# A change to a kernel

A Trainium2 kernel in raw Bass. Each change is traced through the code before it is run; then its result is given, and at the end why.

## The inputs

From the reference program:

~~~python
kernel_name = 'mk_seq_postln_d1_jaxref_r4_5ff36b'
~~~

The reference program's inputs, by name, type and shape:

~~~text
L0_attn_x: float32 [8, 512, 256]
L0_attn_W_disp: float32 [256, 256]
L0_attn_W_val: float32 [256, 256]
L0_attn_rel_pos_emb: float32 [64, 16]
L0_attn_strain_fused_w: float32 [32, 16]
L0_attn_strain_fused_b: float32 [32]
L0_attn_pos_proj_w: float32 [16, 16]
L0_attn_bond_out_w: float32 [1, 16]
L0_attn_damage_out_w: float32 [1, 16]
L0_attn_damage_out_b: float32 [1]
L0_attn_c_proj_w: float32 [256, 256]
L0_ffn_W1: float32 [1024, 256]
L0_ffn_b1: float32 [1024]
L0_ffn_W2: float32 [256, 1024]
L0_ffn_b2: float32 [256]
~~~

## The kernel

This version passes the check below. Parts that the changes do not touch are left out, as marked.

~~~python
import concourse.bass as bass
from concourse import mybir
from concourse.alu_op_type import AluOpType as ALU
from contextlib import ExitStack
ACT = mybir.ActivationFunctionType
AX_X = mybir.AxisListType.X
F32 = mybir.dt.float32
P = 128
B, T, C = 8, 512, 256
NH, HS, BD = 16, 16, 16
W = 64
FF = 4 * C
# ... lines 13 to 15 left out
CC = C // P
TB = T // P
KB = T // W
MS = W // 4
SLOTS = 8
BAND = 2 * W
# ... lines 22 to 27 stand in the diff
def on_vector(w):
    return sum(1 for v in range(w) if v not in POOL_SLOTS)
def on_pool(w):
    return w - on_vector(w)
ND, NP_ = on_vector(W), on_pool(W)
def gelu_groups():
    groups, w = [], 0
    while w < W:
        pair = w not in POOL_SLOTS and w % 4 < 3 and w + 1 not in POOL_SLOTS
# ... lines 37 to 41 left out
def gelus_through(w):
    return sum(1 for first, _ in GELUS if first <= w)
def first_token(w):
    return W - 4 - 4 * (w // 4)
def post_ln_block(nc, xT, x_rows, w_disp, w_valT, relT, strain_wT, strain_b, pos_wT, bond_w, damage_w,
                  damage_b, c_projT, w1T, b1, w2T, b2, out):
    scratch = nc.dram_tensor("band_scratch", (KB, W, NH * BAND), F32, kind="Internal").ap()
    with ExitStack() as ctx:
        def sb(name, *shape):
            return ctx.enter_context(nc.sbuf_tensor(name, list(shape), F32))
        def sem(name):
            return ctx.enter_context(nc.semaphore(name))
        ring = sb("ring", P, SLOTS, HG, T)
        G = sb("G", P, HG, W + T)
        xg = sb("xg", P, CC, T)
        xv = sb("xv", P, CC, W + T)
        lg_sb = sb("lg_sb", P, 2, T)
        L = sb("L", P, TB * HG, 2, W, HPG)
        E_ = sb("E_", P, TB, NH, W)
# ... lines 61 to 63 left out
        o_sb = sb("o_sb", P, 2, C)
        oT_sb = sb("oT_sb", P, 2, CC, P)
        xt = sb("xt", P, TB, C)
        x1T = sb("x1T", P, CC, HALF)
        hT = sb("hT", P, FC, HALF)
        mx = sb("mx", P, TB * NH)
        rden = sb("rden", P, 2, NH)
        stats = sb("stats", P, 2 * TB, 6)
        mv = sb("mv", P, 2 * TB, 2)
        ve = sb("ve", P, 2 * TB)
        rstd = sb("rstd", P, 2 * TB)
        minus_half = sb("minus_half", P, 1)
        Wc = sb("Wc", P, CC, HG, P)
        wv = sb("wv", P, CC, C)
        cp = sb("cp", P, CC, C)
        w1 = sb("w1", P, CC, FF)
        w2 = sb("w2", P, FC, C)
# ... lines 81 to 83 left out
        mask = sb("mask", P, W)
        posb = sb("posb", P, W)
# ... lines 86 to 88 left out
        b2_sb = sb("b2_sb", P, C)
# ... lines 90 to 93 left out
        rel = ring[0:16, 1, 2, 0:W]
        wtmp = hT[:].rearrange("p a b -> p (a b)")
        def ps(name):
            return ctx.enter_context(nc.psum_tensor(name, [P, 512], F32))
        lg_ps = [ps("lg_ps0"), ps("lg_ps1")]
        lt_ps = ps("lt_ps")
# ... lines 100 to 106 stand in the diff
        tern_step, tern_done = sem("tern_step"), sem("tern_done")
        scratch_zero = sem("scratch_zero")
        xg_in, xv_in, xt_in = sem("xg_in"), sem("xv_in"), sem("xt_in")
        g_full, g_evac = sem("g_full"), sem("g_evac")
        diff_dve, diff_pool = sem("diff_dve"), sem("diff_pool")
        gelu_done, slot_used = sem("gelu_done"), sem("slot_used")
        lg_evac = sem("lg_evac")
# ... lines 114 to 120 stand in the diff
        v_full, v_evac = sem("v_full"), sem("v_evac")
        ot_full, ot_evac = sem("ot_full"), sem("ot_evac")
        cp_full, sum_done, stat_done = sem("cp_full"), sem("sum_done"), sem("stat_done")
        aggr_done, ve_done, rstd_done = sem("aggr_done"), sem("ve_done"), sem("rstd_done")
        norm_done = sem("norm_done")
        xt_full, xt_evac, b2_added = sem("xt_full"), sem("xt_evac"), sem("b2_added")
        h_full, h_gelu = sem("h_full"), sem("h_gelu")
        f2_full = sem("f2_full")
        stored = sem("stored")
        def wait(eng, s, n):
# ... lines 131 to 142 stand in the diff
            def load(dst, src, s):
                sp.dma_start(dst, src).then_inc(s, 16)
            load(wd, w_disp.rearrange("(g p) c -> p g c", p=64), loads_a)
            load(xg[:], xT[0].rearrange("(c p) t -> p c t", p=P), xg_in)
            load(rel, relT, loads_a)
            sp.wait_ge(zeros_done, 1)
            for h in range(HPG):
                load(bdiag[16 * h:16 * h + 16, 32 * h:32 * h + 32], strain_wT, loads_a)
                load(ppw[:, h, 0:16], pos_wT, loads_a)
                load(sbias[32 * h:32 * h + 32, :], strain_b.rearrange("(f a) -> f a", a=1), loads_a)
                for kind, src in ((0, bond_w), (1, damage_w)):
                    row = 32 * h + 16 * kind
                    dst = bass.AP(tensor=wlog[:].tensor, offset=row * 128 + 16 * kind + h, ap=[[128, 16], [36, 4], [1, 1]])
                    with nc.allow_non_contiguous_dma(reason="64 weights, once"):
                        load(dst, bass.AP(tensor=src.tensor, offset=0, ap=[[1, 16], [0, 4], [1, 1]]), loads_a)
            load(dbias[:, 0:1], damage_b.partition_broadcast(P), loads_b)
            load(b2_sb[:], b2.partition_broadcast(P), loads_b)
            load(b1_sb[:], b1, loads_b)
            load(wv[:], w_valT.rearrange("(c p) n -> p c n", p=P), loads_b)
            load(cp[:], c_projT.rearrange("(c p) n -> p c n", p=P), loads_b)
            load(w1[:], w1T.rearrange("(c p) n -> p c n", p=P), loads_c)
            load(w2[:], w2T.rearrange("(c p) n -> p c n", p=P), loads_c)
            sp.wait_ge(zeros_done, 2)
            ez = E_[:, :, :, :].rearrange("p a b c -> p (a b c)")
# ... lines 167 to 200 stand in the diff
        def _(act):
            act.wait_ge(loads_b, 80)
            nc.scalar.mul(dbias[:, 1:2], dbias[:, 0:1], 0.5).then_inc(prep_done, 1)
            act.wait_ge(loads_c, 32)
            nc.scalar.activation(wtmp, w1[:].rearrange("p a b -> p (a b)"), ACT.Abs,
                                 accum_out=tern[:, 0:1]).then_inc(tern_sum, 1)
# ... lines 207 to 215 stand in the diff
                        wait(act, diff_pool, NP_ * j + on_pool(w + n))
                        nc.scalar.activation(v, v, ACT.Gelu, bias=posb[:, w:w + 1]).then_inc(gelu_done, 1)
                    else:
# ... lines 219 to 254 stand in the diff
        def strain_operands(w):
            k, lo = W - 1 - w, first_token(w)
            return ring[:, w % SLOTS, :, lo:T], G[:, :, W + lo - k:W + T - k], G[:, :, W + lo:W + T]
        @block.gpsimd
        def _(pool):
            nc.gpsimd.memset(ones[:], 1.0).then_inc(tern_step, 1)
            pool.wait_ge(tern_step, 1)
            nc.gpsimd.affine_select(out=ident[:], in_=ones[:], pattern=[[-1, P]], compare_op=ALU.is_equal, fill=0.0,
                                    base=0, channel_multiplier=1).then_inc(prep_done, 1)
            nc.gpsimd.memset(mask[:], 0.0).then_inc(tern_step, 1)
            pool.wait_ge(tern_step, 2)
            nc.gpsimd.affine_select(out=mask[:], in_=mask[:], pattern=[[1, W]], compare_op=ALU.is_ge, fill=MASKED,
                                    base=1 - W, channel_multiplier=1).then_inc(prep_done, 1)
# ... lines 268 to 312 stand in the diff
            for z in (ring[0:64, 1, 0, 0:P], ring[0:16, 1, 1, 0:P], wlog[:]):
                ins = nc.vector.memset(z, 0.0)
            ins.then_inc(zeros_done, 1)
            nc.vector.memset(E_[:], 0.0).then_inc(zeros_done, 1)
            for z in (G[:, :, 0:W], xv[:, :, 0:W], lg_ps[0][:], lg_ps[1][:]):
                ins = nc.vector.memset(z, 0.0)
            ins.then_inc(zeros_done, 1)
            dve.wait_ge(wc_made, 1)
            for c in range(CC):
                ins = nc.vector.tensor_copy(Wc[:, c, :, :].rearrange("p g n -> p (g n)"), ms_ps[c][:])
            ins.then_inc(wc_made, 1)
            dve.wait_ge(pos_made, 1)
            nc.vector.tensor_scalar(posb[:], lt_ps[:, 0:W], sbias[:, 0:1], None, ALU.add).then_inc(pos_made, 1)
            def ternary():
                def step(ins):
                    steps[0] += 1
                    ins.then_inc(tern_step, 1)
# ... lines 330 to 332 left out
                step(nc.vector.tensor_scalar(tern[:, 2:4], o_ps[:, 0:2], 1.0 / (FF * C), 1e-8, ALU.mult, ALU.max))
                step(nc.vector.reciprocal(tern[:, 4:6], tern[:, 2:4]))
                for n, wt in enumerate((w1, w2)):
                    v = wt[:].rearrange("p a b -> p (a b)")
                    r = wtmp
                    step(nc.vector.tensor_scalar(r, v, tern[:, 4 + n:5 + n], MAGIC, ALU.mult, ALU.add))
                    step(nc.vector.tensor_scalar(r, r, MAGIC, 1.0, ALU.subtract, ALU.min))
                    step(nc.vector.scalar_tensor_tensor(out=r, in0=r, scalar=-1.0, in1=v, op0=ALU.max, op1=ALU.subtract))
                    step(nc.vector.tensor_tensor(v, v, r, ALU.add))
                nc.vector.tensor_copy(tern[:, 6:7], tern[:, 4:5]).then_inc(tern_done, 1)
            def g_copy(j):
                for hg in range(HG):
                    wait(dve, g_full, 4 * j + hg + 1)
                    if hg == 0:
                        wait(dve, diff_pool, NP_ * j)
                        wait(dve, diff_dve, ND * j)
# ... lines 349 to 354 stand in the diff
                                               op1=ALU.subtract).then_inc(diff_dve, 1)
            def logits_out(j, m):
                wait(dve, slot_used, 64 * j + 4 * m + 4)
                wait(dve, lt_full, 16 * j + m - 1)
                nc.vector.tensor_copy(lg_sb[:, m % 2, :], lg_ps[m % 2][:]).then_inc(lg_evac, 1)
            def logits_turned(j, m):
                wait(dve, lt_full, 16 * j + m + 1)
                if m == 0:
                    wait(dve, logit_done, 1 * j)
                nc.vector.tensor_copy(L[:, :, :, 4 * m:4 * m + 4, :].rearrange("p g y w h -> p g y (w h)"),
                                      lt_ps[:].rearrange("p (g y r) -> p g y r", g=TB * HG, y=2)).then_inc(lt_evac, 1)
# ... lines 366 to 489 stand in the diff
            pe.wait_ge(loads_a, 16 * (2 + 5 * HPG))
            pe.wait_ge(zeros_done, 3)
            for c in range(CC):
                for hg in range(HG):
                    ins = nc.tensor.matmul(ms_ps[c][:, hg * P:(hg + 1) * P], wd[:, hg, c * P:(c + 1) * P], bdiag,
                                           start=True, stop=True)
            ins.then_inc(wc_made, 1)
            nc.tensor.matmul(lt_ps[:, 0:W], ppw.rearrange("p h f -> p (h f)"), rel, start=True,
                             stop=True).then_inc(pos_made, 1)
            pe.wait_ge(wc_made, 2)
            def project_g(j, hg):
                if hg == 0:
                    wait(pe, xg_in, 16 * j + 16)
                    wait(pe, pt_evac, 16 * j - 16)
# ... lines 504 to 510 stand in the diff
            def slot_logits(j, w):
                wait(pe, gelu_done, NG * j + gelus_through(w))
                m, s = w // 4, w % 4
                if s == 0:
                    wait(pe, lg_evac, 16 * j + m - 1)
                lo = first_token(w)
                for hg in range(HG):
                    ins = nc.tensor.matmul(lg_ps[m % 2][32 * hg:32 * hg + 32, lo:T], wlog[:, s, :],
                                           ring[:, w % SLOTS, hg, lo:T], start=(s == 0), stop=(s == 3))
                ins.then_inc(slot_used, 1)
            def turn_logits(j, m):
                wait(pe, lg_evac, 16 * j + m + 1)
                wait(pe, lt_evac, 16 * j + m)
                for tb in range(TB):
                    ins = nc.tensor.transpose(lt_ps[:, tb * P:(tb + 1) * P], lg_sb[:, m % 2, tb * P:(tb + 1) * P], ident[:])
# ... lines 526 to 536 stand in the diff
                        ins = nc.tensor.matmul(ms_ps[n % 2][:, i * C:(i + 1) * C], xv[:, c, W * kb:W * kb + P],
# ... lines 538 to 558 stand in the diff
                        ins = nc.tensor.matmul(o_ps[64 * half:64 * half + 64, col:col + VW],
                                               pt_sb[:, n % 2, h, 64 * half:64 * half + 64],
# ... lines 561 to 655 stand in the diff
            for hg in range(HG):
                project_g(0, hg)
            pe.wait_ge(prep_done, 5)
            pe.wait_ge(loads_b, 80)
            batches(pe, body)
def kernel(**inputs):
# ... lines 662 to 689 left out
    result = nc.dram_tensor("out_0", (B, T, C), F32, kind="ExternalOutput").ap()
# ... lines 691 to 693 left out
~~~

## The check

Each version is built for the chip and then run in the instruction-level simulator with its race detector on. The run must end, and the outputs must be finite and agree with the reference within bounds. A version can fail by a data race, a semaphore race, a deadlock, NaN or inf, wrong values, a read of memory that it has not written, or a refusal by the build. The simulator fills memory that was never written with NaN and refuses most reads of bytes that still belong to an earlier tile.

## Change 1, to the kernel above

~~~diff
--- before.py
+++ after.py
@@ -22,6 +22,11 @@
 VW = HS + 1
 FC = FF // P
 HALF = 2 * P
+LEAD = 6
+TANH, COMBINE, MASK, MAXIMUM, EXP = 5, 7, 9, 10, 15
+VALUES = 9
+BANDS = 21
+TURN0, HIDDEN0, FEED0, TURN1, NEXT_G, HIDDEN1, FEED1 = 46, 48, 54, 57, 54, 60, 65
 MAGIC = 1.5 * 2.0 ** 23
 MASKED = -1e30
 POOL_SLOTS = frozenset(w for w in range(W) if w % 8 in (2, 4, 7))
@@ -100,7 +105,7 @@
         pt_ps = [ps("pt_ps0"), ps("pt_ps1")]
         o_ps = ps("o_ps")
         ms_ps = [ps("ms_ps0"), ps("ms_ps1")]
-        g_ps = [pt_ps[0], pt_ps[1], o_ps, pt_ps[0]]
+        g_ps = [pt_ps[0], pt_ps[1], o_ps, ms_ps[1]]
         loads_a, loads_b, loads_c = sem("loads_a"), sem("loads_b"), sem("loads_c")
         zeros_done, prep_done = sem("zeros_done"), sem("prep_done")
         wc_made, pos_made, tern_sum, tern_tot = sem("wc_made"), sem("pos_made"), sem("tern_sum"), sem("tern_tot")
@@ -114,7 +119,7 @@
         lt_full, lt_evac = sem("lt_full"), sem("lt_evac")
         tanh_done, logit_done, masked = sem("tanh_done"), sem("logit_done"), sem("masked")
         max_done, sub_done, exp_done = sem("max_done"), sem("sub_done"), sem("exp_done")
-        skew_out = sem("skew_out")
+        skew_out = [sem(f"skew_out{i}") for i in range(TB)]
         band_in = [sem(f"band_in{i}") for i in range(4)]
         pt_full, pt_evac, pv_done = sem("pt_full"), sem("pt_evac"), sem("pv_done")
         den_done, o_norm = sem("den_done"), sem("o_norm")
@@ -131,12 +136,19 @@
             if not isinstance(n, int) or n > 0:
                 eng.wait_ge(s, n)
         def batches(eng, body):
-            body(0, main=True, post=False, ahead=True)
-            body(1, main=True, post=True, ahead=True)
+            body(0, main=True, post=False, late=False, ahead=True)
+            body(1, main=True, post=True, late=False, ahead=True)
             with eng.Fori(2, B - 1) as j:
-                body(j, main=True, post=True, ahead=True)
-            body(B - 1, main=True, post=True, ahead=False)
-            body(B, main=False, post=True, ahead=False)
+                body(j, main=True, post=True, late=True, ahead=True)
+            body(B - 1, main=True, post=True, late=True, ahead=False)
+            body(B, main=False, post=True, late=True, ahead=False)
+            body(B + 1, main=False, post=False, late=True, ahead=False)
+        def due(j, step, at, post, late):
+            if post and step == at:
+                return j - 1
+            if late and step == at - W:
+                return j - 2
+            return None
         block = ctx.enter_context(nc.Block())
         @block.sync
         def _(sp):
@@ -167,34 +179,39 @@
             zdst = scratch.rearrange("k r n -> (k r) n").rearrange("(a p) n -> p a n", p=P)
             for a in range(2):
                 sp.dma_start(zdst[:, 2 * a:2 * a + 2, :], ez.rearrange("p (a n) -> p a n", a=2)).then_inc(scratch_zero, 16)
-            def body(j, main, post, ahead):
+            def body(j, main, post, late, ahead):
                 if ahead:
                     wait(sp, g_full, 4 * j + 4)
                     load(xg[:], xT[bass.ds(j + 1, 1)].rearrange("a (c p) t -> p (a c) t", p=P), xg_in)
-                if not post:
+                if not (post or late):
                     sp.wait_ge(scratch_zero, 32)
                 if post:
                     wait(sp, v_full, 4 * j - 4)
                     load(xv[:, :, W:W + T], xT[bass.ds(j - 1, 1)].rearrange("a (c p) t -> p (a c) t", p=P), xv_in)
+                if late:
+                    wait(sp, norm_done, 8 * j - 8)
+                    load(out[bass.ds(j - 2, 1)].rearrange("a (n p) c -> p (a n) c", p=P), xt[:], stored)
+                if post:
                     wait(sp, stored, 16 * j - 16)
                     load(xt[:], x_rows[bass.ds(j - 1, 1)].rearrange("a (n p) c -> p (a n) c", p=P), xt_in)
-                    wait(sp, exp_done, 1 * j)
+                    sp.wait_ge(scratch_zero, 32)
                     wait(sp, pv_done, 16 * j - 16)
                     for tb in range(TB):
+                        wait(sp, exp_done, 4 * j - 4 + tb + 1)
                         for half in range(2):
                             src = E_[64 * half:64 * half + 64, tb, :, :]
                             dst = bass.AP(tensor=scratch.tensor, offset=(2 * tb + half) * W * NH * BAND + 1,
                                           ap=[[NH * BAND + 1, W], [BAND, NH], [1, W]])
-                            sp.dma_start(dst, src).then_inc(skew_out, 16)
-                    wait(sp, skew_out, 128 * j)
+                            sp.dma_start(dst, src).then_inc(skew_out[tb], 16)
                     for n in range(TB * HG):
                         tb, hg = n // HG, n % HG
+                        if hg == 0:
+                            sp.wait_ge(scratch_zero, 32)
+                            wait(sp, skew_out[tb], 32 * j)
                         wait(sp, pt_full, 16 * j - 16 + max(n - 3, 0))
                         src = scratch[2 * tb:2 * tb + 2, :, hg * HPG * BAND:(hg + 1) * HPG * BAND]
                         load(band[:, n % 4, :, :].rearrange("p h n -> p (h n)"),
                              src.rearrange("k r n -> (k r) n"), band_in[n % 4])
-                    wait(sp, norm_done, 8 * j)
-                    load(out[bass.ds(j - 1, 1)].rearrange("a (n p) c -> p (a n) c", p=P), xt[:], stored)
             batches(sp, body)
             sp.wait_ge(stored, 16 * B)
         @block.scalar
@@ -207,9 +224,9 @@
             act.wait_ge(tern_sum, 1)
             nc.scalar.activation(wtmp, w2[:].rearrange("p a b -> p (a b)"), ACT.Abs,
                                  accum_out=tern[:, 1:2]).then_inc(tern_sum, 1)
-            def gelus(j, first, last):
+            def gelu(j, step):
                 for w, n in GELUS:
-                    if not first <= w < last:
+                    if w != step:
                         continue
                     v = ring[:, w % SLOTS:w % SLOTS + n, :, first_token(w):T].rearrange("p s g t -> p (s g) t")
                     if w in POOL_SLOTS:
@@ -219,36 +236,33 @@
                         wait(act, diff_dve, ND * j + on_vector(w + n))
                         nc.scalar.activation(v, v, ACT.Gelu).then_inc(gelu_done, 1)
             def hidden_gelu(j, n):
-                wait(act, h_full, 8 * j - 8 + n + 1)
-                if n >= 4:
-                    wait(act, f2_full, 4 * j - 4 + 2)
-                elif n == 0:
-                    wait(act, f2_full, 4 * j - 4)
+                wait(act, h_full, 8 * j + n + 1)
+                if n == 4:
+                    wait(act, f2_full, 4 * j + 2)
+                if n == 0:
+                    wait(act, f2_full, 4 * j)
                 for i in range(2):
                     f = 2 * (n % 4) + i
-                    ins = nc.scalar.activation(hT[:, f, :], ms_ps[(n + 1 + n // 4) % 2][:, i * HALF:(i + 1) * HALF],
+                    ins = nc.scalar.activation(hT[:, f, :], ms_ps[(n + 1) % 2][:, i * HALF:(i + 1) * HALF],
                                                ACT.Gelu, bias=b1_sb[:, f:f + 1])
                 ins.then_inc(h_gelu, 1)
-            def body(j, main, post, ahead):
-                for m in range(MS):
-                    if post and m == 2:
+            def body(j, main, post, late, ahead):
+                for step in range(W):
+                    if main:
+                        gelu(j, step)
+                    if post and step == TANH:
                         wait(act, lt_evac, 16 * j)
                         nc.scalar.activation(L[:, :, 1, :, :], L[:, :, 1, :, :], ACT.Tanh,
                                              bias=dbias[:, 1:2], scale=0.5).then_inc(tanh_done, 1)
-                    if post and m == 4:
+                    if post and step == EXP:
                         wait(act, sub_done, 1 * j)
-                        e = E_[:].rearrange("p a b c -> p (a b c)")
-                        nc.scalar.activation(e, e, ACT.Exp).then_inc(exp_done, 1)
-                    if main:
-                        gelus(j, 4 * m, 4 * m + 2)
-                    if post and m in (12, 14):
-                        hidden_gelu(j, 2 * m - 24)
-                        hidden_gelu(j, 2 * m - 23)
-                    if main:
-                        gelus(j, 4 * m + 2, 4 * m + 4)
-                    if post and m in (12, 14):
-                        hidden_gelu(j, 2 * m - 22)
-                        hidden_gelu(j, 2 * m - 21)
+                        for tb in range(TB):
+                            e = E_[:, tb, :, :].rearrange("p b c -> p (b c)")
+                            nc.scalar.activation(e, e, ACT.Exp).then_inc(exp_done, 1)
+                    for n in range(8):
+                        at = HIDDEN0 + 1 + n + n // 2 if n < 4 else HIDDEN1 + 1 + n - 4
+                        if (b := due(j, step, at, post, late)) is not None:
+                            hidden_gelu(b, n)
             act.wait_ge(prep_done, 5)
             act.wait_ge(pos_made, 2)
             batches(act, body)
@@ -268,45 +282,43 @@
             nc.gpsimd.memset(minus_half[:], -0.5).then_inc(prep_done, 1)
             nc.gpsimd.memset(V1[:, :, :, HS:VW], 1.0).then_inc(prep_done, 1)
             pool.wait_ge(prep_done, 5)
-            def strains(j, m):
-                for w in range(4 * m, 4 * m + 4):
-                    if w in POOL_SLOTS:
-                        wait(pool, g_evac, 4 * j + 4)
-                        wait(pool, slot_used, 64 * j + w - SLOTS + 1)
-                        out_w, past, now = strain_operands(w)
-                        nc.gpsimd.tensor_tensor(out_w, past, now, ALU.subtract).then_inc(diff_pool, 1)
+            def strain(j, w):
+                if w in POOL_SLOTS:
+                    wait(pool, g_evac, 4 * j + 4)
+                    wait(pool, slot_used, 64 * j + w - SLOTS + 1)
+                    out_w, past, now = strain_operands(w)
+                    nc.gpsimd.tensor_tensor(out_w, past, now, ALU.subtract).then_inc(diff_pool, 1)
             def rstd_of(j, n):
-                wait(pool, ve_done, 8 * j - 8 + n + 1)
+                wait(pool, ve_done, 8 * j + n + 1)
                 nc.gpsimd.tensor_tensor(rstd[:, n:n + 1], ve[:, n:n + 1], minus_half[:], ALU.pow).then_inc(rstd_done, 1)
             def add_b2(j, half):
-                wait(pool, xt_full, 2 * j - 2 + half + 1)
+                wait(pool, xt_full, 2 * j + half + 1)
                 for n in range(2):
                     ins = nc.gpsimd.tensor_tensor(xt[:, 2 * half + n, :], xt[:, 2 * half + n, :], b2_sb[:], ALU.add)
                 ins.then_inc(b2_added, 1)
-            def body(j, main, post, ahead):
-                for m in range(MS):
-                    if post and m == 3:
+            def body(j, main, post, late, ahead):
+                for step in range(W):
+                    if main and step < W - LEAD:
+                        strain(j, step + LEAD)
+                    if ahead and step >= W - LEAD:
+                        strain(j + 1, step + LEAD - W)
+                    if post and step == MASK:
                         wait(pool, logit_done, 1 * j)
                         nc.gpsimd.tensor_tensor(E_[:, 0, :, :], E_[:, 0, :, :],
                                                 mask[:].unsqueeze(1).to_broadcast([P, NH, W]),
                                                 ALU.add).then_inc(masked, 1)
-                    if post and 9 <= m < 13:
-                        rstd_of(j, m - 9)
-                    if post and m == 12:
-                        add_b2(j, 0)
-                    if post and m == 14:
-                        rstd_of(j, 4)
-                        rstd_of(j, 5)
-                        add_b2(j, 1)
-                    if main and m < MS - 1:
-                        strains(j, m + 1)
-                    if ahead and m == MS - 1:
-                        strains(j + 1, 0)
-                    if post and m == MS - 1:
-                        rstd_of(j, 6)
-                        rstd_of(j, 7)
+                    for tb in range(TB):
+                        if post and step == BANDS + 12 + 5 * tb:
+                            rstd_of(j - 1, tb)
+                    for half, turn, feed in ((0, TURN0, FEED0), (1, TURN1, FEED1)):
+                        if (b := due(j, step, turn + 3, post, late)) is not None:
+                            add_b2(b, half)
+                        for n in range(2):
+                            if (b := due(j, step, feed + 4 + n, post, late)) is not None:
+                                rstd_of(b, TB + 2 * half + n)
             pool.wait_ge(pos_made, 2)
-            strains(0, 0)
+            for w in range(LEAD):
+                strain(0, w)
             batches(pool, body)
         @block.vector
         def _(dve):
@@ -349,6 +361,8 @@
                     nc.vector.tensor_copy(G[:, hg, W:W + T], g_ps[hg][:]).then_inc(g_evac, 1)
                 wait(dve, g_evac, 4 * j + 4)
             def strain(j, w):
+                if w in POOL_SLOTS:
+                    return
                 wait(dve, slot_used, 64 * j + w - SLOTS + 1)
                 out_w, past, now = strain_operands(w)
                 nc.vector.scalar_tensor_tensor(out=out_w, in0=past, scalar=posb[:, w:w + 1], in1=now, op0=ALU.add,
@@ -366,124 +380,124 @@
             e_rows = E_[:].rearrange("p a b c -> p (a b) c")
             def combine(j):
                 wait(dve, tanh_done, 1 * j)
-                wait(dve, skew_out, 128 * j - 128)
+                for tb in range(TB):
+                    wait(dve, skew_out[tb], 32 * j - 32)
                 for h in range(HPG):
                     ins = nc.vector.scalar_tensor_tensor(
                         out=E_[:].rearrange("p a (g h) w -> p (a g) h w", h=HPG)[:, :, h, :], in0=L[:, :, 1, :, h],
                         scalar=-5.0, in1=L[:, :, 0, :, h], op0=ALU.mult, op1=ALU.add)
                 ins.then_inc(logit_done, 1)
-            def less_maximum(j):
+            def maximum(j):
                 wait(dve, masked, 1 * j)
                 nc.vector.tensor_reduce(mx[:], e_rows, AX_X, ALU.max).then_inc(max_done, 1)
+            def less_maximum(j):
                 wait(dve, max_done, 1 * j)
                 nc.vector.tensor_tensor(e_rows, e_rows, mx[:].unsqueeze(2).to_broadcast([P, TB * NH, W]),
                                         ALU.subtract).then_inc(sub_done, 1)
             def values_out(j, n):
-                wait(dve, v_full, 4 * j - 4 + n + 1)
+                wait(dve, v_full, 4 * j + n + 1)
                 nc.vector.tensor_copy(V1[:, 2 * n:2 * n + 2, :, 0:HS].rearrange("p k h d -> p (k h) d"),
                                       ms_ps[n % 2][:].rearrange("p (k d) -> p k d", d=HS)).then_inc(v_evac, 1)
             def band_turned(j, n):
-                wait(dve, pt_full, 16 * j - 16 + n + 1)
-                wait(dve, pv_done, 16 * j - 16 + max(n - 1, 0))
+                wait(dve, pt_full, 16 * j + n + 1)
+                wait(dve, pv_done, 16 * j + max(n - 1, 0))
                 nc.vector.tensor_copy(pt_sb[:, n % 2, :, :].rearrange("p h t -> p (h t)"),
                                       pt_ps[n % 2][:]).then_inc(pt_evac, 1)
             def attention_out(j, tb):
                 o = o_ps[:, 0:NH * VW].rearrange("p (h d) -> p h d", d=VW)
-                wait(dve, pv_done, 16 * j - 16 + 4 * tb + 4)
+                wait(dve, pv_done, 16 * j + 4 * tb + 4)
                 nc.vector.reciprocal(rden[:, tb % 2, :], o[:, :, HS]).then_inc(den_done, 1)
-                wait(dve, den_done, 4 * j - 4 + tb + 1)
-                wait(dve, ot_full, 4 * j - 4 + max(tb - 1, 0))
+                wait(dve, den_done, 4 * j + tb + 1)
+                wait(dve, ot_full, 4 * j + max(tb - 1, 0))
                 nc.vector.tensor_tensor(o_sb[:, tb % 2, :].rearrange("p (h d) -> p h d", d=HS), o[:, :, 0:HS],
                                         rden[:, tb % 2, :].unsqueeze(2).to_broadcast([P, NH, HS]),
                                         ALU.mult).then_inc(o_norm, 1)
             def attention_turned(j, tb):
-                wait(dve, ot_full, 4 * j - 4 + tb + 1)
-                wait(dve, cp_full, 4 * j - 4 + max(tb - 1, 0))
+                wait(dve, ot_full, 4 * j + tb + 1)
+                wait(dve, cp_full, 4 * j + max(tb - 1, 0))
                 nc.vector.tensor_copy(oT_sb[:, tb % 2, :, :].rearrange("p c t -> p (c t)"),
                                       ms_ps[0][:, 0:CC * P]).then_inc(ot_evac, 1)
-            def sum_and_stats(j, n, product, arrived, value):
+            def sum_and_stats(j, n, arrived, value):
                 row = xt[:, n % TB, :]
+                product = ms_ps[1 if n < TB else (n + 1) % 2][:, 0:C]
                 wait(dve, arrived, value)
                 nc.vector.tensor_tensor(row, product, row, ALU.add).then_inc(sum_done, 1)
-                wait(dve, sum_done, 8 * j - 8 + n + 1)
+                wait(dve, sum_done, 8 * j + n + 1)
                 nc.vector.bn_stats(stats[:, n, :], row).then_inc(stat_done, 1)
                 dve.wait_ge(zeros_done, 3)
-                wait(dve, stat_done, 8 * j - 8 + n + 1)
+                wait(dve, stat_done, 8 * j + n + 1)
                 nc.vector.bn_aggr(mv[:, n, :], stats[:, n, :]).then_inc(aggr_done, 1)
-                wait(dve, aggr_done, 8 * j - 8 + n + 1)
+                wait(dve, aggr_done, 8 * j + n + 1)
                 nc.vector.tensor_scalar(ve[:, n:n + 1], mv[:, n, 1:2], EPS, None, ALU.add).then_inc(ve_done, 1)
             def normalise(j, n):
-                wait(dve, rstd_done, 8 * j - 8 + n + 1)
+                wait(dve, rstd_done, 8 * j + n + 1)
                 nc.vector.tensor_scalar(xt[:, n % TB, :], xt[:, n % TB, :], mv[:, n, 0:1], rstd[:, n:n + 1],
                                         ALU.subtract, ALU.mult).then_inc(norm_done, 1)
             def tokens_turned(j, half):
-                wait(dve, xt_full, 2 * j - 2 + half + 1)
+                wait(dve, xt_full, 2 * j + half + 1)
                 if half:
-                    wait(dve, h_full, 8 * j - 8 + 4)
+                    wait(dve, h_full, 8 * j + 4)
+                else:
+                    wait(dve, h_full, 8 * j)
                 nc.vector.tensor_copy(x1T[:].rearrange("p c (n t) -> p n c t", n=2),
-                                      ms_ps[half][:].rearrange("p (n c t) -> p n c t", n=2, c=CC)).then_inc(xt_evac, 1)
-            def body(j, main, post, ahead):
-                for m in range(MS):
-                    if post and m == 0:
+                                      ms_ps[0][:].rearrange("p (n c t) -> p n c t", n=2, c=CC)).then_inc(xt_evac, 1)
+            def body(j, main, post, late, ahead):
+                for step in range(W):
+                    m = step // 4
+                    if ahead and step == W - LEAD:
+                        g_copy(j + 1)
+                    if post and step == 0:
                         logits_out(j - 1, MS - 1)
-                        logits_turned(j - 1, MS - 2)
-                    if post and m == 1:
+                    if main and step % 4 == 0 and m:
+                        logits_out(j, m - 1)
+                    if post and step == COMBINE:
+                        combine(j)
+                    if post and step == 3:
                         logits_turned(j - 1, MS - 1)
-                    if post and m == 2:
-                        combine(j)
-                    if main and m >= 1:
-                        logits_out(j, m - 1)
-                    if main and m >= 2:
-                        logits_turned(j, m - 2)
-                    if post and m == 3:
+                    if main and step % 4 == 3 and m:
+                        logits_turned(j, m - 1)
+                    for n in range(4):
+                        if post and step == VALUES + 2 + 2 * n:
+                            values_out(j - 1, n)
+                    for tb in range(TB):
+                        at = step - BANDS - 5 * tb
+                        if post and 1 <= at < 5:
+                            band_turned(j - 1, 4 * tb + at - 1)
+                        if post and at == 6:
+                            attention_out(j - 1, tb)
+                        if post and at == 8:
+                            attention_turned(j - 1, tb)
+                    for half, turn in ((0, TURN0 + 1), (1, TURN1 + 2)):
+                        if (b := due(j, step, turn, post, late)) is not None:
+                            tokens_turned(b, half)
+                    if main and step < W - LEAD:
+                        strain(j, step + LEAD)
+                    if ahead and step >= W - LEAD:
+                        strain(j + 1, step + LEAD - W)
+                    if post and step == MAXIMUM:
+                        maximum(j)
+                    if post and step == MAXIMUM + 2:
                         less_maximum(j)
-                    if post and m in (4, 5):
-                        values_out(j, 2 * (m - 4))
-                        values_out(j, 2 * (m - 4) + 1)
-                    if ahead and m == MS - 1:
-                        g_copy(j + 1)
-                    todo = [w for w in range(4 * m + 4, 4 * m + 8) if w % W not in POOL_SLOTS]
-                    for i in range(4):
-                        if post and 7 <= m < 11:
-                            band_turned(j, 4 * (m - 7) + i)
-                        if i < len(todo):
-                            w = todo[i]
-                            if main and m < MS - 1:
-                                strain(j, w)
-                            if ahead and m == MS - 1:
-                                strain(j + 1, w - W)
-                        if post and 8 <= m < 12 and i == 1:
-                            attention_turned(j, m - 8)
-                        if post and 8 <= m < 12 and i == 3:
+                    for tb in range(TB):
+                        at = step - BANDS - 5 * tb
+                        if post and at == 11:
                             wait(dve, xt_in, 16 * j)
-                            sum_and_stats(j, m - 8, ms_ps[1][:, 0:C], cp_full, 4 * j - 4 + m - 8 + 1)
-                        if post and 9 <= m < 13 and i == 0:
-                            normalise(j, m - 9)
-                    if post and 7 <= m < 11:
-                        attention_out(j, m - 7)
-                    if post and m == 11:
-                        tokens_turned(j, 0)
-                    if post and m == 13:
-                        wait(dve, b2_added, 2 * j - 1)
-                        sum_and_stats(j, 4, ms_ps[1][:, 0:C], f2_full, 4 * j - 4 + 1)
-                        sum_and_stats(j, 5, ms_ps[0][:, 0:C], f2_full, 4 * j - 4 + 2)
-                        tokens_turned(j, 1)
-                    if post and m == 14:
-                        normalise(j, 4)
-                        normalise(j, 5)
-                    if post and m == 15:
-                        wait(dve, b2_added, 2 * j)
-                        sum_and_stats(j, 6, ms_ps[0][:, 0:C], f2_full, 4 * j - 4 + 3)
-                        sum_and_stats(j, 7, ms_ps[1][:, 0:C], f2_full, 4 * j - 4 + 4)
-                        normalise(j, 6)
-                        normalise(j, 7)
-                    if not post and m == 6:
+                            sum_and_stats(j - 1, tb, cp_full, 4 * j - 4 + tb + 1)
+                        if post and at == 14:
+                            normalise(j - 1, tb)
+                    for n in range(TB):
+                        feed = (FEED0 if n < 2 else FEED1) + n % 2
+                        if (b := due(j, step, feed + 2, post, late)) is not None:
+                            wait(dve, b2_added, 2 * b + n // 2 + 1)
+                            sum_and_stats(b, TB + n, f2_full, 4 * b + n + 1)
+                        if (b := due(j, step, feed + 6, post, late)) is not None:
+                            normalise(b, TB + n)
+                    if not (post or late) and step == 24:
                         ternary()
                         dve.wait_ge(scratch_zero, 32)
             g_copy(0)
-            for w in range(4):
-                if w not in POOL_SLOTS:
-                    strain(0, w)
+            for w in range(LEAD):
+                strain(0, w)
             batches(dve, body)
         @block.tensor
         def _(pe):
@@ -504,7 +518,7 @@
                 if hg == 2:
                     wait(pe, o_norm, 4 * j - 4)
                 if hg == 3:
-                    wait(pe, g_evac, 4 * j + 1)
+                    wait(pe, sum_done, 8 * j - 8 - 3)
                 for c in range(CC):
                     ins = nc.tensor.matmul(g_ps[hg][:], Wc[:, c, hg, :], xg[:, c, :], start=(c == 0), stop=(c == CC - 1))
                 ins.then_inc(g_full, 1)
@@ -526,11 +540,11 @@
                 ins.then_inc(lt_full, 1)
             def values(j, n):
                 if n == 0:
-                    wait(pe, xv_in, 16 * j)
+                    wait(pe, xv_in, 16 * j + 16)
                 if n < 2:
-                    wait(pe, sum_done, 8 * j - 8)
+                    wait(pe, sum_done, 8 * j)
                 else:
-                    wait(pe, v_evac, 4 * j - 4 + n - 1)
+                    wait(pe, v_evac, 4 * j + n - 1)
                 for i in range(2):
                     kb = 2 * n + i
                     for c in range(CC):
@@ -538,21 +552,21 @@
                                                wv[:, c, :], start=(c == 0), stop=(c == CC - 1))
                 ins.then_inc(v_full, 1)
             def turn_band(j, n, main):
-                wait(pe, band_in[n % 4], 64 * j - 64 + 16 * (n // 4) + 16)
+                wait(pe, band_in[n % 4], 64 * j + 16 * (n // 4) + 16)
                 if n < 2:
-                    wait(pe, g_evac, 4 * j + 4 * main)
+                    wait(pe, g_evac, 4 * j + 4 + 4 * main)
                 else:
-                    wait(pe, pt_evac, 16 * j - 16 + n - 1)
+                    wait(pe, pt_evac, 16 * j + n - 1)
                 for h in range(HPG):
                     ins = nc.tensor.transpose(pt_ps[n % 2][:, h * P:(h + 1) * P], band[:, n % 4, h, :], ident[:])
                 ins.then_inc(pt_full, 1)
             def weigh_values(j, n):
                 tb, hg = n // HG, n % HG
-                wait(pe, pt_evac, 16 * j - 16 + n + 1)
+                wait(pe, pt_evac, 16 * j + n + 1)
                 if n == 0:
-                    wait(pe, v_evac, 4 * j)
+                    wait(pe, v_evac, 4 * j + 4)
                 if hg == 0:
-                    wait(pe, o_norm, 4 * j - 4 + tb)
+                    wait(pe, o_norm, 4 * j + tb)
                 for h in range(HPG):
                     for half in range(2):
                         col = (hg * HPG + h) * VW
@@ -561,95 +575,90 @@
                                                V1[:, 2 * tb + half, hg * HPG + h, :], start=True, stop=True)
                 ins.then_inc(pv_done, 1)
             def turn_attention(j, tb):
-                wait(pe, o_norm, 4 * j - 4 + tb + 1)
+                wait(pe, o_norm, 4 * j + tb + 1)
                 if tb == 0:
-                    wait(pe, v_evac, 4 * j)
+                    wait(pe, v_evac, 4 * j + 4)
                 for c in range(CC):
                     ins = nc.tensor.transpose(ms_ps[0][:, c * P:(c + 1) * P], o_sb[:, tb % 2, c * P:(c + 1) * P], ident[:])
                 ins.then_inc(ot_full, 1)
             def project_attention(j, tb):
-                wait(pe, ot_evac, 4 * j - 4 + tb + 1)
-                wait(pe, sum_done, 8 * j - 8 + tb)
+                wait(pe, ot_evac, 4 * j + tb + 1)
+                wait(pe, sum_done, 8 * j + tb)
                 for c in range(CC):
                     ins = nc.tensor.matmul(ms_ps[1][:, 0:C], oT_sb[:, tb % 2, c, :], cp[:, c, :],
                                            start=(c == 0), stop=(c == CC - 1))
                 ins.then_inc(cp_full, 1)
             def turn_tokens(j, half):
-                wait(pe, norm_done, 8 * j - 8 + 2 * half + 2)
+                wait(pe, norm_done, 8 * j + 2 * half + 2)
                 if half == 0:
-                    wait(pe, ot_evac, 4 * j)
+                    wait(pe, ot_evac, 4 * j + 4)
                 else:
-                    wait(pe, sum_done, 8 * j - 8 + 5)
+                    wait(pe, sum_done, 8 * j + 6)
                 for n in range(2):
                     for c in range(CC):
-                        ins = nc.tensor.transpose(ms_ps[half][:, (n * CC + c) * P:(n * CC + c + 1) * P],
+                        ins = nc.tensor.transpose(ms_ps[0][:, (n * CC + c) * P:(n * CC + c + 1) * P],
                                                   xt[:, 2 * half + n, c * P:(c + 1) * P], ident[:])
                 ins.then_inc(xt_full, 1)
-            def hidden(j, n):
-                if n in (0, 4):
-                    wait(pe, xt_evac, 2 * j - 2 + n // 4 + 1)
-                    wait(pe, sum_done, 8 * j - 8 + (4 if n == 0 else 6))
+            def hidden(j, n, ahead=False):
+                if n % 4 == 0:
+                    wait(pe, xt_evac, 2 * j + n // 4 + 1)
+                    wait(pe, sum_done, 8 * j + (4 if n == 0 else 6))
+                if n == 4 and ahead:
+                    wait(pe, g_evac, 4 * j + 12)
                 if n % 4 >= 2:
-                    wait(pe, h_gelu, 8 * j - 8 + n - 1)
+                    wait(pe, h_gelu, 8 * j + n - 1)
                 for i in range(2):
                     f = 2 * (n % 4) + i
                     for c in range(CC):
-                        ins = nc.tensor.matmul(ms_ps[(n + 1 + n // 4) % 2][:, i * HALF:(i + 1) * HALF],
+                        ins = nc.tensor.matmul(ms_ps[(n + 1) % 2][:, i * HALF:(i + 1) * HALF],
                                                w1[:, c, f * P:(f + 1) * P], x1T[:, c, :],
                                                start=(c == 0), stop=(c == CC - 1))
                 ins.then_inc(h_full, 1)
             def feed_out(j, n):
-                wait(pe, h_gelu, 8 * j - 8 + 4 * (n // 2) + 4)
-                bank = (1, 0, 0, 1)[n]
+                wait(pe, h_gelu, 8 * j + 4 * (n // 2) + 4)
                 for f in range(FC):
-                    ins = nc.tensor.matmul(ms_ps[bank][:, 0:C], hT[:, f, (n % 2) * P:(n % 2 + 1) * P], w2[:, f, :],
+                    ins = nc.tensor.matmul(ms_ps[(n + 1) % 2][:, 0:C], hT[:, f, (n % 2) * P:(n % 2 + 1) * P], w2[:, f, :],
                                            start=(f == 0), stop=(f == FC - 1))
                 ins.then_inc(f2_full, 1)
-            def body(j, main, post, ahead):
-                for m in range(MS):
-                    for s in range(4):
-                        if post and 7 <= m < 11:
-                            turn_band(j, 4 * (m - 7) + s, main)
-                        if main:
-                            slot_logits(j, 4 * m + s)
-                        if s == 1 and post and m == 0:
-                            turn_logits(j - 1, MS - 1)
-                        if s == 1 and main and m >= 1:
-                            turn_logits(j, m - 1)
-                        if post and m in (4, 5) and s in (1, 3):
-                            values(j, 2 * (m - 4) + s // 2)
-                        if post and 7 <= m < 11:
-                            weigh_values(j, 4 * (m - 7) + s)
-                        if post and 8 <= m < 12 and s == 0:
-                            turn_attention(j, m - 8)
-                        if post and 8 <= m < 12 and s == 1:
-                            project_attention(j, m - 8)
-                        if post and m == 11 and s == 3:
-                            turn_tokens(j, 0)
-                        if post and m == 12 and s in (0, 2):
-                            hidden(j, s)
-                            hidden(j, s + 1)
-                        if post and m == 13 and s in (0, 1):
-                            feed_out(j, s)
-                        if post and m == 13 and s == 2:
-                            turn_tokens(j, 1)
-                        if post and m == 13 and s == 3:
-                            hidden(j, 4)
-                            hidden(j, 5)
-                        if post and m == 14 and s == 1:
-                            hidden(j, 6)
-                            hidden(j, 7)
-                        if post and m == 14 and s == 3:
-                            feed_out(j, 2)
-                        if post and m == 15 and s == 1:
-                            feed_out(j, 3)
-                        if ahead and m == 14 and s < 3:
-                            project_g(j + 1, s)
-                        if ahead and m == 15 and s == 0:
-                            project_g(j + 1, 3)
-                    if not post and m == 13:
+            def body(j, main, post, late, ahead):
+                for step in range(W):
+                    for tb in range(TB):
+                        at = step - BANDS - 5 * tb
+                        if post and 0 <= at < 4:
+                            turn_band(j - 1, 4 * tb + at, main)
+                    if main:
+                        slot_logits(j, step)
+                    if post and step == 1:
+                        turn_logits(j - 1, MS - 1)
+                    if main and step % 4 == 1 and step > 4:
+                        turn_logits(j, step // 4 - 1)
+                    for n in range(4):
+                        if post and step == VALUES + 2 * n:
+                            values(j - 1, n)
+                    for tb in range(TB):
+                        at = step - BANDS - 5 * tb
+                        if post and 2 <= at < 6:
+                            weigh_values(j - 1, 4 * tb + at - 2)
+                        if post and at == 7:
+                            turn_attention(j - 1, tb)
+                        if post and at == 9:
+                            project_attention(j - 1, tb)
+                    if post and step == TURN0:
+                        turn_tokens(j - 1, 0)
+                    for n in range(8):
+                        at = HIDDEN0 + n + n // 2 if n < 4 else HIDDEN1 + n - 4
+                        if (b := due(j, step, at, post, late)) is not None:
+                            hidden(b, n, ahead)
+                    for n in range(4):
+                        if (b := due(j, step, (FEED0 if n < 2 else FEED1) + n % 2, post, late)) is not None:
+                            feed_out(b, n)
+                        if ahead and step == NEXT_G + n:
+                            project_g(j + 1, n)
+                    if post and step == TURN1:
+                        turn_tokens(j - 1, 1)
+                    if not (post or late) and step == 52:
                         pe.wait_ge(tern_done, 1)
-                    if not post and m == 3:
+                    if not (post or late) and step == 12:
                         pe.wait_ge(g_evac, HG)
                         pe.wait_ge(tern_sum, 2)
                         nc.tensor.matmul(o_ps[:, 0:2], ones[:], tern[:, 0:2], start=True, stop=True).then_inc(tern_tot, 1)
~~~

### Trace

1. Hunks in order.
 - Constants: `LEAD = 6` and the step numbers.
 - `g_ps[3]`: bank pt_ps[0] becomes ms_ps[1].
 - `skew_out`: four semaphores.
 - `batches`: a `late` flag, a body(B + 1), and `due`.
 - SP: store of batch j-2, `exp_done` per tb, `skew_out[tb]`.
 - ACT: one gelu per step, Exp in four parts, `hidden_gelu` banks.
 - Pool: strains lead by 6; `rstd_of` and `add_b2` are rescheduled.
 - DVE: combine, maximum, values, bands, sums and normalise by step; `tokens_turned` reads ms_ps[0].
 - PE: `project_g` hg 3 waits on `sum_done`; `turn_tokens`, `hidden` and `feed_out` change banks.

2. Does `due` cover each batch once? A stage at 65 (feed_out 2) has no step 65 in body j, so it runs at step 1 of body j+1, where `j - 2` names the same batch. Batch 0: front half in body 1, tail in body 2, the first with late=True. Batch 7: front in body 8, tail in body 9. Body 1 has late=False, so batch -1 never appears. The coverage is exact.

3. SP counts. Body j waits `norm_done, 8 * j - 8`, which is batches 0 to j-2, then stores batch j-2. The following `wait(sp, stored, 16 * j - 16)` counts j-1 stores before xt is reloaded. Body 9 stores batch 7 at norm_done 64; the end wait is 128 = 8 stores. `v_full, 4 * j - 4` frees xv from batch j-2. Each line agrees.

4. Can a band load read scratch before its rows land? Body j adds 2×16 to each `skew_out[tb]`, and SP waits `32 * j`, the whole total. The Trainium skill says only the full count means all data landed; no partial value is waited on. Rows of tb lie in scratch[2tb:2tb+2]; the last skew index, 1+63·2049+15·128+63 = 131071, is the last element of its 64·2048 block, given NH·BAND = 2048. Other tb blocks stay untouched. Old band reads are closed by `pv_done, 16 * j - 16`. Combine waits all four at 32j-32 before overwriting E_. The Exp parts give 4 increments per body and SP waits 4j-4+tb+1, matching.

5. ms_ps[1] as the new g bank. At body j step 57, `project_g(j + 1, 3)` waits 8(j+1)-11 = 8j-3 = 8(j-1)+5: batch j-1, n=4, which read bank (4+1)%2 = 1 from feed_out 0. Body 0 gives -3, skipped; bank 1 is idle there. For project_g(0,3), `pe.wait_ge(wc_made, 2)` frees it. The hidden gelus on that bank precede, because feed_out 0 waited h_gelu 8b+4.

6. Who next writes ms_ps[1]? hidden(b,4) at step 60 waits `g_evac, 4 * j + 12` with b=j-1: 4j+8, exactly g_copy(j+1) finished. In body 0 no hidden runs; the next writer is values(0,1) at step 11 of body 1, whose `sum_done, 0` is skipped. Is that a race with g_copy(1)? PE first runs slot_logits(1,0), which waits a gelu, which waits diff_dve of strain(1,0), which DVE issues after `wait(dve, g_evac, 8)`. Closed by that chain.

7. pt and o banks. project_g(j+1,0/1) wait pt_evac 16j; hg 2 waits o_norm 4j: both batch j-1 complete. turn_band n<2 waits g_evac 4(j-1)+8 = 4j+4, so g_copy(j) is over, and weigh_values follows through pt_evac. In body 8 main=0 gives 32, all g copies. The ternary o_ps use is fenced by tern_done at step 52, before step 56.

8. Remaining feed-forward banks. hidden n and its gelu use (n+1)%2 on both sides: 1,0,1,0,1,0,1,0. n%4≥2 waits h_gelu 8b+n-1, the gelu of n-2. hidden 0 waits xt_evac and sum_done 8b+4 (bank 1 free of attention products); hidden 4 waits 8b+6. feed_out uses 1,0,1,0, and the sums n=4..7 read 1,0,1,0. turn_tokens half 1 in bank 0 waits 8b+6, the n=5 sum on bank 0. values n<2 wait sum_done 8b, every earlier sum. hT: gelu 4 waits f2_full 4b+2. x1T: tokens_turned waits h_full 8b or 8b+4. All close.

9. Deadlock, by the steps of a middle body.
 - PE 46 turn_tokens 0 needs normalise 1 (DVE 40) and ot_evac 4 (DVE 44).
 - PE 48 hidden 0 needs xt_evac and sum 4, both DVE 47; DVE 47 needs PE 46 and cp_full from PE 45.
 - PE 51 and 52 need gelus of ACT 49 and 50.
 - PE 54 needs ACT 53.
 - PE 57 needs DVE 56 and 57; DVE sum 5 there needs b2 from Pool 49 and feed_out 1 from PE 55.
 - DVE 58 g_copy needs PE 57 and Pool strain 63, Pool step 57, which needs PE slot 55.
 - DVE 59 needs turn_tokens from PE 57; PE 60 needs DVE 58 and 59.
 - Pool 60 needs xt_full (PE 57) and g_evac (DVE 58).
 
 No wait points forward.

10. Across the body boundary: ACT step 0 runs hidden_gelu 7 of h_full from PE 63; PE steps 1 and 2 feed out; DVE sums at 3 and 4; Pool rstd 5 and 6; normalise 7 and 8; then SP stores and reloads xt, first used at DVE 32. PE values at 9 need xv_in, which SP issues before waiting on norm_done. Counters with n stay in order: rstd, sum and norm of n=6,7 precede n=0 of the next batch.

11. Logits. DVE step 0 logits_out, PE 1 turn, DVE 3 logits_turned(j-1,15), ACT 5 Tanh at lt_evac 16j, DVE 7 combine, then logits_turned(j,0), which waits `logit_done, 1 * j`, so L is not overwritten early. Mask, maximum and subtract chain through masked, max_done, sub_done. The Trainium skill warns that the DVE drain does not protect a same-engine dependency; here maximum and less_maximum carry semaphores.

12. Lead of 6 in 8 ring slots: strain w waits slot_used 64j+w-7, the use of slot w-8; at step s that is slot s-2, already issued on PE. A gelu pair at w needs strain w+1, issued at step w-5. At startup slots 0 to 5 are written after g_copy(0), by which time the weight staging in slot 1 was consumed by wc_made. The other staging views are in left-out lines.

13. Forecast: no fault found. The riskiest access is project_g hg 3 writing ms_ps[1]; `sum_done, 8 * j - 8 - 3` before it and `g_evac, 4 * j + 12` after it close it. The residual risk is an ordering missed among the many rescheduled stages. The version is expected to pass.

Verdict before the run: it passes the check (chance of passing: 87 in 100).

### Result

The version passed the check.

## Why change 1 passed

A near version deadlocked:

~~~text
DeadlockException: Deadlock detected!
simulate(): machine quiescent with 55 timeline(s) still parked — deadlock:
  core 0 I-1184: parked on SemWait { wait: SyncWait { sync_type: semaphore, id: 151, ant_name: Some("ve_done"), wait_mode: sem_ge_imm, wait_value: Some(3), wait_reg: None }, receive_overhead_ns: 35 }
  core 0 I-1965: parked on SemWait { wait: SyncWait { sync_type: semaphore, id: 154, ant_name: Some("xt_full"), wait_mode: sem_ge_imm, wait_value: Some(1), wait_reg: None }, receive_overhead_ns: 7 }
[cut]
~~~

From that version to this one (the hunks that bear on the fault; 6 others are left out):

~~~diff
--- before.py
+++ after.py
@@ -25,7 +25,7 @@
 LEAD = 6
 TANH, COMBINE, MASK, MAXIMUM, EXP = 5, 7, 9, 10, 15
-VALUES = 8
+VALUES = 9
 BANDS = 21
-TURN0, HIDDEN0, FEED0, TURN1, NEXT_G, HIDDEN1 = 41, 43, 49, 53, 54, 59
+TURN0, HIDDEN0, FEED0, TURN1, NEXT_G, HIDDEN1, FEED1 = 46, 48, 54, 57, 54, 60, 65
 MAGIC = 1.5 * 2.0 ** 23
 MASKED = -1e30
@@ -144,4 +144,10 @@
             body(B, main=False, post=True, late=True, ahead=False)
             body(B + 1, main=False, post=False, late=True, ahead=False)
+        def due(j, step, at, post, late):
+            if post and step == at:
+                return j - 1
+            if late and step == at - W:
+                return j - 2
+            return None
         block = ctx.enter_context(nc.Block())
         @block.sync
@@ -464,8 +468,7 @@
                         if post and at == 8:
                             attention_turned(j - 1, tb)
-                    if post and step == TURN0 + 1:
-                        tokens_turned(j - 1, 0)
-                    if post and step == TURN1 + 1:
-                        tokens_turned(j - 1, 1)
+                    for half, turn in ((0, TURN0 + 1), (1, TURN1 + 2)):
+                        if (b := due(j, step, turn, post, late)) is not None:
+                            tokens_turned(b, half)
                     if main and step < W - LEAD:
                         strain(j, step + LEAD)
@@ -483,14 +486,11 @@
                         if post and at == 14:
                             normalise(j - 1, tb)
-                    if post and step in (FEED0 + 2, FEED0 + 3):
-                        wait(dve, b2_added, 2 * j - 1)
-                        sum_and_stats(j - 1, step - FEED0 + 2, f2_full, 4 * j - 4 + step - FEED0 - 1)
-                    if post and step in (FEED0 + 6, FEED0 + 7):
-                        normalise(j - 1, step - FEED0 - 2)
-                    if late and step in (1, 2):
-                        wait(dve, b2_added, 2 * j - 2)
-                        sum_and_stats(j - 2, 5 + step, f2_full, 4 * j - 8 + 2 + step)
-                    if late and step in (4, 5):
-                        normalise(j - 2, 2 + step)
+                    for n in range(TB):
+                        feed = (FEED0 if n < 2 else FEED1) + n % 2
+                        if (b := due(j, step, feed + 2, post, late)) is not None:
+                            wait(dve, b2_added, 2 * b + n // 2 + 1)
+                            sum_and_stats(b, TB + n, f2_full, 4 * b + n + 1)
+                        if (b := due(j, step, feed + 6, post, late)) is not None:
+                            normalise(b, TB + n)
                     if not (post or late) and step == 24:
                         ternary()
@@ -646,19 +646,15 @@
                     if post and step == TURN0:
                         turn_tokens(j - 1, 0)
+                    for n in range(8):
+                        at = HIDDEN0 + n + n // 2 if n < 4 else HIDDEN1 + n - 4
+                        if (b := due(j, step, at, post, late)) is not None:
+                            hidden(b, n, ahead)
                     for n in range(4):
-                        if post and step == HIDDEN0 + n + n // 2:
-                            hidden(j - 1, n)
-                        if post and step == HIDDEN1 + n:
-                            hidden(j - 1, 4 + n, ahead)
+                        if (b := due(j, step, (FEED0 if n < 2 else FEED1) + n % 2, post, late)) is not None:
+                            feed_out(b, n)
                         if ahead and step == NEXT_G + n:
                             project_g(j + 1, n)
-                    if post and step in (FEED0, FEED0 + 1):
-                        feed_out(j - 1, step - FEED0)
                     if post and step == TURN1:
                         turn_tokens(j - 1, 1)
-                    if post and step == W - 1:
-                        feed_out(j - 1, 2)
-                    if late and step == 0:
-                        feed_out(j - 2, 3)
                     if not (post or late) and step == 52:
                         pe.wait_ge(tern_done, 1)
~~~

The most fragile place is `turn_tokens(j - 1, 0)`, which transposes into ms_ps[0], the bank holding attention transposes. It waits `ot_evac, 4 * j + 4` for batch j-1, so all four `attention_turned` calls must be reachable before it. For tb=3, `turn_attention` runs on PE at 21+15+7 = 43 and `attention_turned` on DVE at 44.

The near version had `TURN0` = 41. PE would stop there waiting for an `ot_evac` that needs its own `turn_attention` two steps later, a cycle that can never clear. The message fits. DVE at step 42 parks in `tokens_turned` on xt_full 1, before the sum of n=2 later in that step. Pool at step 43 parks on ve_done 3, which that sum would have raised. The pairing of parked lines with engines is likely, since the message names the instructions only by ids and names no engine. `HIDDEN0` = 43 also preceded the fourth sum, at DVE 47, which `hidden` n=0 requires.

Here `TURN0` = 46 and `HIDDEN0` = 48: PE 46 follows DVE 44, and PE 48 follows DVE 47. `FEED1` = 65 passes the body's end; `due` carries it to step 1 of the next body as batch j-2. The deciding rule is from the code: an engine's own queue order against its waits.

The trace in hindsight. The forecast was right. Step 9 decided it: it pairs PE 46 with `ot_evac` from DVE 44 and PE 48 with DVE 47, the edges the near version broke. Step 12 is incomplete: `rel` in slot 1 is read by the matmul that raises `pos_made`, and `dve.wait_ge(pos_made, 1)` covers it. Step 12 also rests on left-out lines for other staging views and for the gelu grouping. The pass settles, in the simulator, the doubt of step 13 about a missed ordering among the moved stages; the chip was not run.

To carry over. When stages of a software pipeline are moved by step constants, list for each moved stage the step on every engine that raises each semaphore it waits for, and check that none lies later in that same engine's own queue or behind a stage waiting on it.
